# A change to a kernel

A Trainium2 kernel in raw Bass. Each change is traced through the code before it is run; then its result is given, and at the end why.

## The inputs

From the reference program:

~~~python
kernel_name = 'mk_seq_postln_d1_jaxref_r4_b46bf4'
~~~

The reference program's inputs, by name, type and shape:

~~~text
L0_attn_x: float32 [2, 2048, 256]
L0_attn_w_qkv: float32 [768, 256]
L0_attn_w_o: float32 [256, 256]
L0_attn_ln1_g: float32 [256]
L0_attn_ln1_b: float32 [256]
L0_attn_ln2_g: float32 [256]
L0_attn_ln2_b: float32 [256]
L0_attn_mlp_w1: float32 [1024, 256]
L0_attn_mlp_b1: float32 [1024]
L0_attn_mlp_w2: float32 [256, 1024]
L0_attn_mlp_b2: float32 [256]
L0_ffn_wqkv: float32 [2, 256, 1536]
L0_ffn_q_scale: float32 [2, 64]
L0_ffn_k_scale: float32 [2, 64]
L0_ffn_wo: float32 [2, 512, 256]
L0_ffn_ln_g: float32 [2, 256]
L0_ffn_ln_b: float32 [2, 256]
L0_ffn_w1: float32 [2, 256, 1364]
L0_ffn_b1: float32 [2, 1364]
L0_ffn_w2: float32 [2, 682, 256]
L0_ffn_b2: float32 [2, 256]
~~~

## The kernel

This version passes the check below. Parts that the changes do not touch are left out, as marked.

~~~python
from contextlib import ExitStack
import concourse.bass as bass
import numpy as np
from concourse import mybir
F32 = mybir.dt.float32
F32R = mybir.dt.float32r
I32 = mybir.dt.int32
ALU = mybir.AluOpType
ACT = mybir.ActivationFunctionType
AX = mybir.AxisListType
P = 128
B, SEQ, D = 2, 2048, 256
TOK = B * SEQ
NCH = TOK // P
U = 4
ITERS = NCH // U
KD = D // P
GT = 4 * P
NGRP = TOK // GT
LAYERS = 2
EPS = 1e-5
RING = 4
SPLIT = 8
VRING = 4
MASKED = -1.0e30
BIG = 3.0e38
class Attention:
    def __init__(self, heads, dim, rows, row_step):
        self.NH, self.DH = heads, dim
        self.NP = heads // 2
        self.R = rows
        self.RS = row_step
        self.HPT = P // row_step
        self.NT = heads // self.HPT
        self.OC = heads * dim
        self.KO = self.OC // P
        self.QKV = 3 * self.OC
        self.WCOLS = KD * self.QKV + self.KO * D
    def head(self, p, i):
        row, tiles = p % self.HPT, 2 * (p // self.HPT)
        return (tiles + i) * self.HPT + row
ATT_A = Attention(heads=16, dim=16, rows=48, row_step=64)
ATT_B = Attention(heads=8, dim=64, rows=64, row_step=64)
class Mlp:
    def __init__(self, hidden, gated, turns, z_banks, first_z_banks, early):
        self.H, self.gated = hidden, gated
        self.TURNS, self.Y = turns, turns[2:6]
        self.Z, self.FIRST_Z = z_banks, first_z_banks
        self.EARLY = early
        self.NF = -(-hidden // P)
        self.rows = [min(P, hidden - P * f) for f in range(self.NF)]
        self.FULL = hidden // P * P
        self.REST = hidden - self.FULL
        self.LAST = 64 + self.REST
        self.IN = 2 * self.FULL + self.LAST if gated else hidden
        self.WCOLS = KD * self.IN + self.NF * D
MLP_A = Mlp(4 * D, False, (0, 4, 5, 6, 7, 3), (1, 2), (0, 1), 4)
MLP_B = Mlp(int(D * 4 * 2 / 3), True, (0, 2, 6, 7, 1, 3), (4, 5), (0, 2), 2)
WA = max(ATT_A.WCOLS, ATT_B.WCOLS)
WM = max(MLP_A.WCOLS, MLP_B.WCOLS)
A_FIRST, A_LAST = -3, NCH + 2
def a_chunk(n):
    return 0 <= n < NCH
def a_batch_first(n):
    return n % (NCH // B) == 0
def a_keys(n):
    before, now = (n - 1) % 3, n % 3
    lo, hi = min(before, now), max(before, now)
    return slice(lo, hi + 1, hi - lo), (0 if now == lo else 1)
def a_round(i):
    return i // 4, i % 4
def a_steps():
    return [(s, r, 4 * s + r) for s in range(A_FIRST, A_LAST) for r in range(4)]
B_FIRST, B_LAST = -3, NCH + 2
def b_chunk(n):
    return 0 <= n < NCH
# ... lines 77 to 83 stand in the diff
    return n % 3 == 2
def b_extras(layer, n):
    return layer * (NCH - B) + (n + 1) - (n // (NCH // B) + 1)
def b_followed(n):
    return b_chunk(n + 1) and not b_batch_first(n + 1)
def b_rolls(layer, n):
    return sum(m % 3 == n % 3 and b_followed(m) for m in [*range(NCH)] * layer + [*range(n + 1)])
def b_columns(n):
    return slice(0 if b_batch_first(n) else -1, P)
def b_projected(n, part):
    return [(1, 2, 5), (3, 4, 6)][n][part] if n < 2 else 3 * n + (2, 1, 3)[part]
def b_steps():
    return range(B_FIRST, B_LAST)
def build(nc, io):
    x_state = nc.dram_tensor("x_state", ((LAYERS + 1) * TOK, D), F32, kind="Internal").ap()
    x_state_sh = nc.dram_tensor("x_state_sh", ((LAYERS + 1) * (TOK + P), P), F32, kind="Internal").ap()
    x_extra = nc.dram_tensor("x_extra", (LAYERS * NCH, 8, P), F32, kind="Internal").ap()
    x_mid = nc.dram_tensor("x_mid", (TOK, D), F32, kind="Internal").ap()
    x_mid_sh = nc.dram_tensor("x_mid_sh", (TOK + P, P), F32, kind="Internal").ap()
    ctx = ExitStack()
    with ctx:
        def sbuf(name, shape, dt=F32, at=ctx):
            return at.enter_context(nc.sbuf_tensor(name, shape, dt))
        def sem(name):
            return ctx.enter_context(nc.semaphore(name))
        psum = ctx.enter_context(nc.psum_tensor("psum", [P, 8, 512], F32))
        bank = [psum[:, i, :] for i in range(8)]
        work = bank[0:3]
        scores = bank[3:5]
        probs_t = bank[5:7]
        heads_out = bank[7]
        w_raw = sbuf("w_raw", [P, max(WA, WM)])
        wa_hi, wa_lo = sbuf("wa_hi", [P, WA], F32R), sbuf("wa_lo", [P, WA], F32R)
        wm_hi, wm_lo = sbuf("wm_hi", [P, WM], F32R), sbuf("wm_lo", [P, WM], F32R)
        ident = sbuf("ident", [P, P])
        zero_row = sbuf("zero_row", [P, 2, P])
        minus_half = sbuf("minus_half", [P, 16])
        vec_a = sbuf("vec_a", [P, 16])
        vec_b = sbuf("vec_b", [P, 16])
        row_b2 = sbuf("row_b2", [P, D])
        g_in = [sbuf(f"g_in{i}", [P, 4, 3, P]) for i in range(2)]
        g_z = sbuf("g_z", [P, 4, D])
        warm = sbuf("warm", [P, 1])
        f_stats = sbuf("f_stats", [P, 4, 6])
        f_mv = sbuf("f_mv", [P, 4, 2])
        f_ve = sbuf("f_ve", [P, 4])
        f_rstd = sbuf("f_rstd", [P, 4])
        g_stats = sbuf("g_stats", [P, 4, 6])
        g_mv = sbuf("g_mv", [P, 4, 2])
        g_ve = sbuf("g_ve", [P, 4])
        g_rstd = sbuf("g_rstd", [P, 4])
        g_h32 = sbuf("g_h32", [P, KD, GT])
        g_h_hi, g_h_lo = sbuf("g_h_hi", [P, KD, GT], F32R), sbuf("g_h_lo", [P, KD, GT], F32R)
        y_out = sbuf("y_out", [P, 2, D])
        x_in = sbuf("x_in", [P, U, 2, P])
        x_res = sbuf("x_res", [P, 2, D])
        b_h_hi, b_h_lo = sbuf("b_h_hi", [P, 2, D], F32R), sbuf("b_h_lo", [P, 2, D], F32R)
        h_hi, h_lo = b_h_hi[:, 0, :], b_h_lo[:, 0, :]
        a_o_hi, a_o_lo = b_h_hi[:, 1, :], b_h_lo[:, 1, :]
        mask = sbuf("mask", [P, 2 * P])
# ... lines 144 to 153 left out
        b_probs = sbuf("b_probs", [P, 2, 4, 1 + P], at=b_ctx)
        bp_now, bp_before = [sbuf(n, [P, 2, 4, P], at=b_ctx) for n in ("bp_now", "bp_before")]
        extra_t = sbuf("extra_t", [8, P], at=b_ctx)
# ... lines 157 to 215 left out
        SA = sems("a", """load0 load1 load2 load3 res0 res1 store0 store1 params phase_set
            ln_step ln_rstd z_ready xt_ready h32_ready h_hi h_lo
            projected v_copied qk_hi qk_lo stack_t kt_copied qt_copied
            scores_ready max_ready exp_ready pt_ready pt_copied select_ready pv_done head_copied
            out_steps o_ready o_hi o_lo y_ready""")
        SB = sems("b", """load0 load1 load2 load3 res0 res1 store0 store1 params
            xt_ready h_hi h_lo projected v_copied q_squared k_squared norm2_part norm2_ready rnorm_ready
            rope_ready q_parts k_parts q_rot k_rot qk_t kt_hi qt_hi kt_copied qt_copied
            scores_ready max_ready exp_ready pt_ready pt_copied select_ready extra_ready extra_copied extra_saved extra before_ready roll0 roll1 roll2 kt_twice pv_done
# ... lines 225 to 242 left out
        def sp_attention_a(sp):
# ... lines 244 to 253 left out
            sp.dma_start(ident[:], io["ident"]).then_inc(consts_loaded, 16)
# ... lines 255 to 280 left out
        def sp_attention(sp, layer, opening=False):
# ... lines 282 to 302 left out
            def save_extra(n):
                sp.wait_ge(S["extra_copied"], b_extras(layer, n))
                sp.dma_start(x_extra[g0 + n], extra_t[:]).then_inc(S["extra_saved"], 16)
# ... lines 306 to 350 left out
        def sp_mlp(sp, c, S, layer, opening=False):
# ... lines 352 to 451 left out
        def pe_attention_a(pe):
            c, S = ATT_A, SA
            W0, W1, W2, O = bank[0], bank[1], bank[2], bank[3]
# ... lines 455 to 458 left out
            def transpose_z(m):
# ... lines 460 to 464 left out
                for k in range(KD):
                    mm = nc.tensor.transpose(W2[:, k * P:k * P + P], z[:, k * P:k * P + P], ident[:])
# ... lines 467 to 486 left out
            def transpose_tiles(out, stack, half):
                src = stack[:].rearrange("p h s d -> p (h s d)").bitcast(F32)
                for i in range(4):
                    t = 4 * half + i
                    mm = nc.tensor.transpose(out[:, i * P:i * P + P], src[:, t * P:t * P + P], ident[:])
# ... lines 492 to 504 left out
            def scores(n, r):
# ... lines 506 to 509 left out
                if i >= 2:
                    pe.wait_ge(S["exp_ready"], i - 1)
                pair, now = a_keys(n)
                for j in range(2):
                    for b in range(2):
                        t, rows = 2 * r + j, slice(64 * b, 64 * b + 48)
                        out = bank[4 + 2 * (i % 2) + b][:, j * 256:j * 256 + 256].rearrange("p (a k) -> p a k", a=2)
# ... lines 517 to 522 left out
            def transpose_probs(i):
                n, r = a_round(i)
                pe.wait_ge(S["exp_ready"], i + 1)
# ... lines 526 to 533 left out
                for k in range(4):
                    mm = nc.tensor.transpose(W2[:, k * P:k * P + P], a_probs[:, i % 2, k, :], ident[:])
# ... lines 536 to 550 left out
            def transpose_heads(n):
# ... lines 552 to 555 left out
                for r in range(4):
                    mm = nc.tensor.transpose(W2[:, r * P:r * P + P], head_t[:, r * P:r * P + P], ident[:])
                mm.then_inc(S["out_steps"], 1)
            def transpose_o(n):
# ... lines 560 to 563 left out
                for k in range(KD):
                    mm = nc.tensor.transpose(W1[:, k * P:k * P + P], a_o[:, k * P:k * P + P], ident[:])
# ... lines 566 to 608 left out
            pe.wait_ge(S["exp_ready"], 4 * NCH)
# ... lines 610 to 616 left out
        def pe_attention(pe, layer, opening=False):
            c, S, g0 = ATT_B, SB, layer * NCH
            W0, W1, W2, O = bank[0], bank[2], bank[1], bank[3]
            mlp, behind = mlp_behind(layer)
            early = [bank[i] for i in mlp.Z]
# ... lines 622 to 625 left out
            def transpose_x(n):
                pe.wait_ge(S[f"load{n % U}"], b_load_count(layer, n))
                if n == 2:
                    pe.wait_ge(S["v_copied"], g0 + 1)
                    if layer > 0:
                        pe.wait_ge(behind["y_added"], 4 * NGRP * layer - 1)
                if n == 3:
                    pe.wait_ge(S["h_lo"], g0 + 3)
                if n > 3:
                    pe.wait_ge(S["v_copied"], g0 + n - 1)
                    pe.wait_ge(S["r_copied"], g0 + n - 3)
                src = x_in[:, n % U, :, :].rearrange("p a d -> p (a d)")
                out = early[0][:, n * D:n * D + D] if n < 2 else W2
                for k in range(KD):
                    mm = nc.tensor.transpose(out[:, k * P:k * P + P], src[:, k * P:k * P + P], ident[:])
                mm.then_inc(S["xt_ready"], 1)
            def project(n, part, out):
                for k in range(KD):
                    mm = product3(out[:], b_h_hi[:, n % 2, k * P:k * P + P], b_h_lo[:, n % 2, k * P:k * P + P],
                                  wqkv_hi[:, k, part * 512:part * 512 + 512], wqkv_lo[:, k, part * 512:part * 512 + 512],
                                  k == 0, k == KD - 1)
                mm.then_inc(S["projected"], 1)
            def project_q(n):
                if n == 0:
                    pe.wait_ge(wa_split, (layer + 2) * SPLIT)
                if n < 2:
                    pe.wait_ge(S["h_hi"], g0 + n + 1)
                    pe.wait_ge(S["h_lo"], g0 + n + 1)
                if n >= 2:
                    pe.wait_ge(S["qt_copied"], g0 + n - 1)
                project(n, 0, W0 if n else early[0])
            def project_k(n):
                if n >= 2:
                    pe.wait_ge(S["h_hi"], g0 + n + 1)
                    pe.wait_ge(S["h_lo"], g0 + n + 1)
                    pe.wait_ge(S["kt_copied"], g0 + n - 1)
                elif n == 1:
                    pe.wait_ge(S["k_squared"], g0 + 1)
                project(n, 1, W1 if n else early[1])
            def project_v(n):
                if n == 0:
                    pe.wait_ge(S["q_squared"], g0 + 1)
                elif n == 1:
                    pe.wait_ge(behind["y_added"], 4 * NGRP * max(layer, 1))
                else:
                    pe.wait_ge(S["h_lo"], g0 + min(n + 2, NCH))
                if n >= 3:
                    pe.wait_ge(S["r_copied"], g0 + n - 2)
                project(n, 2, (early[0], O, W2)[min(n, 2)])
            def transpose_rotated(n, i):
                pe.wait_ge(S[["q_rot", "k_rot"][i]], g0 + n + 1)
                pe.wait_ge(S[["q_squared", "k_squared"][i]], g0 + min(n + 2, NCH))
                out = (W0, W1)[i]
                for t in range(4):
                    mm = nc.tensor.transpose(out[:, t * P:t * P + P], rot[i][:, t * P:t * P + P], ident[:])
                mm.then_inc(S["qk_t"], 1)
            def scores(n, r):
                i = 2 * (g0 + n) + r
                if r == 0:
                    pe.wait_ge(S["kt_copied"], g0 + n + 1)
                    pe.wait_ge(S["qt_copied"], g0 + n + 1)
                    if n > 0 and b_twice(n - 1):
# ... lines 688 to 694 stand in the diff
                    t = 2 * r + j
                    outs = []
                    for b in range(2):
                        out = bank[4 + 2 * r + b][:, j * 256:j * 256 + 256].rearrange("p (a k) -> p a k", a=2)
                        outs.append(out[:, 1, :] if b_batch_first(n) else out)
                    for q, k, first, last in ((q_t_hi, k_t_hi, True, False), (q_t_hi, k_t_lo, False, False),
                                              (q_t_lo, k_t_hi, False, True)):
                        for b in range(2):
                            rows = slice(64 * b, 64 * b + 64)
                            mm = nc.tensor.matmul(outs[b], q[rows, t, :], k[rows, t, at, :], start=first, stop=last)
                mm.then_inc(S["scores_ready"], 1)
            def transpose_probs(n, r):
                i = 2 * (g0 + n) + r
                pe.wait_ge(S["exp_ready"], i + 1)
                for k in range(4):
                    mm = nc.tensor.transpose(bank[4 + 2 * r][:, k * P:k * P + P], b_probs[:, r, k, 1:1 + P], ident[:])
# ... lines 711 to 717 stand in the diff
                pe.wait_ge(S["select_ready"], i + 1)
                if r == 0:
                    pe.wait_ge(S["v_copied"], g0 + max(n + 1, 2))
                    if n > 0:
                        pe.wait_ge(S["o_scaled"], g0 + n)
                blocks = [(v_tok[n % 3], bp_now)]
                if not b_batch_first(n):
                    blocks.insert(0, (v_roll[(n - 1) % 2], bp_before))
                    pe.wait_ge(S["extra"], 16 * b_extras(layer, n))
                    pe.wait_ge(S[f"roll{(n - 1) % 3}"], 32 * b_rolls(layer, n - 1))
                for j in range(2):
                    t = 2 * r + j
                    for of, probs_of in blocks:
                        for b in range(2):
                            rows, h = slice(64 * b, 64 * b + 64), 2 * t + b
                            mm = nc.tensor.matmul(O[rows, t * P:t * P + P], of[:, h * 64:h * 64 + 64],
                                                  probs_of[:, r, 2 * b + j, :], start=(of is blocks[0][0]), stop=(of is blocks[-1][0]),
                                                  tile_position=(0, 64 * b))
                mm.then_inc(S["pv_done"], 1)
            def spread_inverse(n):
                pe.wait_ge(S["inv_wide"], g0 + n + 1)
                pe.wait_ge(S["v_copied"], g0 + min(n + 3, NCH))
                if n == NCH - 2:
                    pe.wait_ge(S["y_ready"], g0 + NCH - 3)
                if n == NCH - 1:
                    pe.wait_ge(S["r_copied"], g0 + n)
                for t in range(4):
                    mm = nc.tensor.transpose(W2[:, t * P:t * P + P], b_inv_wide[:, t * P:t * P + P], ident[:])
                mm.then_inc(S["inv_spread"], 1)
            def out_project(n):
                if n == NCH - 4:
                    pe.wait_ge(S["r_copied"], g0 + NCH - 2)
                elif n == NCH - 3:
                    pe.wait_ge(S["kt_copied"], g0 + NCH)
# ... lines 752 to 758 stand in the diff
                    mm = product3(bank[b_out(n)][:, 0:D], b_o_hi[:, k * P:k * P + P], b_o_lo[:, k * P:k * P + P],
                                  wo_hi[:, k, :], wo_lo[:, k, :], k == 0, k == c.KO - 1)
                mm.then_inc(S["wo_ready"], 1)
            if opening == 1:
                transpose_x(0)
                transpose_x(1)
                return
            if opening == 2:
                project_q(0)
                project_k(0)
                return
            if opening == 3:
                project_q(1)
                project_k(1)
                return
            for s in b_steps():
                if b_chunk(s):
                    scores(s, 0)
                    scores(s, 1)
                if b_chunk(s - 1):
                    values(s - 1, 0)
                    values(s - 1, 1)
                    spread_inverse(s - 1)
                if s == NCH + 1:
                    pe.wait_ge(S["pt_copied"], 2 * (g0 + NCH))
                    pe_mlp(pe, MLP_B, MB, layer, opening=1)
                if s == NCH - 1:
                    out_project(s - 2)
                if b_chunk(s + 2) and s + 2 > 1:
                    project_k(s + 2)
                if b_chunk(s) and s > 0:
                    transpose_probs(s, 0)
                if b_chunk(s + 2) and s + 2 > 1:
                    project_q(s + 2)
                if b_chunk(s + 3) and s + 3 > 2:
                    transpose_x(s + 3)
                if s == 0:
                    transpose_probs(s, 0)
                if s == NCH - 2:
                    out_project(s - 2)
                if b_chunk(s) and not b_batch_first(s):
                    transpose_extra(s)
                if b_chunk(s):
                    transpose_probs(s, 1)
                if s == NCH - 1:
                    pe.wait_ge(S["kt_copied"], g0 + NCH)
                    pe.wait_ge(S["qt_copied"], g0 + NCH)
                    pe.wait_ge(S["y_ready"], g0 + NCH - 2)
                    pe_mlp(pe, MLP_B, MB, layer, opening="z")
                if b_chunk(s + 1):
                    transpose_rotated(s + 1, 1)
                    transpose_rotated(s + 1, 0)
                if s == -1:
                    transpose_x(2)
                if b_chunk(s - 2) and s not in (NCH - 2, NCH - 1):
                    out_project(s - 2)
                if s == NCH:
                    pe_mlp(pe, MLP_B, MB, layer, opening=0)
                if b_chunk(s + 2):
                    project_v(s + 2)
# ... lines 819 to 821 left out
        def hidden_bank(c, f, part=0):
            return bank[c.TURNS[(2 * f + part if c.gated else f) % 6]]
        def z_bank(c, t, k):
            return bank[(c.FIRST_Z if t % NGRP == 0 else c.Z)[k]]
        B_LOWS = [("u_lo_dve", 1), ("u_lo_pool", 1), ("u_lo_dve", 2), ("u_lo_pool", 2), ("u_lo_pool", 3), ("u_lo_dve", 3)]
        def pe_mlp(pe, c, S, layer, opening=None):
# ... lines 828 to 831 left out
            y_banks = [[bank[i] for i in c.Y[0:2]], [bank[i] for i in c.Y[2:4]]]
            def transpose_z(t, banks):
                pe.wait_ge(S["z_ready"], t + 1)
                for k in range(KD):
                    for i in range(4):
                        mm = nc.tensor.transpose(bank[banks[k]][:, i * P:i * P + P], g_z[:, i, k * P:k * P + P], ident[:])
# ... lines 838 to 931 left out
        def dve_attention_a(v):
            c, S = ATT_A, SA
            W0, W1, W2 = bank[0], bank[1], bank[2]
# ... lines 935 to 1036 left out
        def dve_attention(v, layer, opening=False):
            c, S, g0 = ATT_B, SB, layer * NCH
            W0, W1, W2, O = bank[0], bank[2], bank[1], bank[3]
# ... lines 1040 to 1088 left out
                    nc.vector.copy_predicated(at[:, :, P:2 * P], not_yet[:].bitcast(I32).unsqueeze(1).to_broadcast([P, 4, P]),
                                              low[:].unsqueeze(2).to_broadcast([P, 4, P])).then_inc(S["max_ready"], 1)
                else:
                    nc.vector.copy_predicated(at[:, :, P + 1:2 * P],
                                              not_yet[:, 1:P].bitcast(I32).unsqueeze(1).to_broadcast([P, 4, P - 1]),
                                              at[:, :, 0:P - 1]).then_inc(S["max_ready"], 1)
                v.wait_ge(S["max_ready"], 3 * i + 1)
                nc.vector.tensor_reduce(top[:, r, :], at[:, :, P + b_columns(n).start:2 * P], AX.X, ALU.max).then_inc(
                    S["max_ready"], 1)
                v.wait_ge(S["max_ready"], 3 * i + 2)
                if r == 0:
                    v.wait_ge(S["rnorm_ready"], g0 + n + 1)
                nc.vector.scalar_tensor_tensor(neg_max[:, r, :].rearrange("p (b j) -> p b j", b=2),
                                               top[:, r, :].rearrange("p (b j) -> p b j", b=2), -1.0,
                                               rnorm[:, n % 3, 4 * r:4 * r + 4].rearrange("p (j b) -> p b j", b=2),
                                               ALU.mult, ALU.mult).then_inc(S["max_ready"], 1)
            def invert_sums(n):
                v.wait_ge(S["exp_ready"], 2 * (g0 + n) + 2)
                if g0 + n > 0:
                    v.wait_ge(S["inv_wide"], g0 + n)
                nc.vector.reciprocal(b_inv[:], row_sum[:, n % 2, :]).then_inc(S["inv_ready"], 1)
            def scale_o(n):
                v.wait_ge(S["r_copied"], g0 + n + 1)
                v.wait_ge(S["pv_done"], 2 * (g0 + n) + 2)
                if g0 + n > 0:
                    v.wait_ge(S["o_lo"], g0 + n)
                nc.vector.tensor_tensor(b_o[:], O[:], b_inv_t[:], ALU.mult).then_inc(S["o_scaled"], 1)
            def o_low(n):
                v.wait_ge(S["o_hi"], g0 + n + 1)
                if n > 0:
                    v.wait_ge(S["wo_ready"], g0 + n)
                nc.vector.tensor_tensor(b_o_lo[:], b_o[:], b_o_hi[:].bitcast(F32), ALU.subtract).then_inc(S["o_lo"], 1)
            def add_residual(n):
                v.wait_ge(S["wo_ready"], g0 + n + 1)
                v.wait_ge(S[f"res{n % 2}"], 16 * ((g0 + n) // 2 + 1))
                v.wait_ge(S[f"store{n % 2}"], 32 + 32 * ((g0 + n) // 2))
                nc.vector.tensor_tensor(y_out[:, n % 2, :], bank[b_out(n)][:, 0:D], x_res[:, n % 2, :], ALU.add).then_inc(S["y_ready"], 1)
            if opening == 1:
                v.wait_ge(S["h_hi"], g0 + 2)
                nc.vector.tensor_tensor(b_h_lo[:].rearrange("p n d -> p (n d)"), bank[mlp_behind(layer)[0].Z[0]][:],
                                        b_h_hi[:].rearrange("p n d -> p (n d)").bitcast(F32), ALU.subtract).then_inc(S["h_lo"], 2)
                return
            if opening == 2:
                norms(0, 1)
                norms(0, 0)
                rotate_q(0)
                rotate_first_k()
                return
            if opening == 3:
                norms(1, 1)
                scale_k(0)
                norms(1, 0)
                return
            if opening == 4:
                if layer == 0:
                    v.wait_ge(MA["f_sum"], NGRP)
                else:
                    v.wait_ge(MB["f_sum"], layer * NGRP)
                return
            for s in b_steps():
                if b_chunk(s):
                    maxima(s, 0)
                    maxima(s, 1)
                if s == NCH - 1:
                    dve_mlp(v, MLP_B, MB, layer, opening=0)
                    add_residual(s - 2)
                if b_chunk(s + 1) and s + 1 > 0:
                    rotate_q(s + 1)
                if s == 0:
                    scale_k(s + 1)
                    h_low(s + 3)
# ... lines 1160 to 1165 stand in the diff
                    dve_mlp(v, MLP_B, MB, layer, opening=1)
                    invert_sums(s)
                if s == NCH - 2:
# ... lines 1169 to 1176 stand in the diff
                    norms(s + 2, 0)
                if b_chunk(s) and s != NCH - 1:
                    invert_sums(s)
                if s == NCH - 1:
                    dve_mlp(v, MLP_B, MB, layer, opening=2)
                    dve_mlp(v, MLP_B, MB, layer, opening=3)
                if b_chunk(s + 1):
                    k_t_low(s + 1)
                    q_t_low(s + 1)
                if s == -1:
                    h_low(2)
                    dve_mlp(v, *mlp_behind(layer), None if layer == 0 else layer - 1, opening="finish_stats")
                if b_chunk(s - 2) and s not in (NCH - 2, NCH - 1):
                    add_residual(s - 2)
        def rotate(engine, i, n, done):
            x = qk[i][:, n % 2, :].rearrange("p (h d) -> p h d", d=64)
            half = 32
            def table(a, lo, hi):
                return rope[:, a, lo:hi].unsqueeze(1).to_broadcast([P, 8, hi - lo])
            engine.tensor_tensor(cos_part[i][:].rearrange("p (h d) -> p h d", d=64), x, table(2 * i, 0, 64),
                                 ALU.mult).then_inc(done, 1)
            s = squares[i][:, n % 2, :].rearrange("p (h d) -> p h d", d=64)
            engine.tensor_tensor(s[:, :, 0:half], x[:, :, half:64], table(2 * i + 1, 0, half), ALU.mult).then_inc(done, 1)
            engine.tensor_tensor(s[:, :, half:64], x[:, :, 0:half], table(2 * i + 1, half, 64), ALU.mult).then_inc(done, 1)
        def m_load_count(c, t, slot):
            per = 16 if c is MLP_A else 48
            return (t - slot) * (per // 2) + per
        def dve_mlp(v, c, S, layer, opening=None):
            vec = vec_a if c is MLP_A else vec_b
            g0c = 4 if c is MLP_A else 0
            def ln_in(slot, i):
                return g_in[slot][:, i, 0:2, :].rearrange("p a d -> p (a d)")
            def norm_stats(t, slot):
                v.wait_ge(S[f"load{slot}"], m_load_count(c, t, slot))
                for i in range(4):
                    ins = nc.vector.bn_stats(g_stats[:, i, :], ln_in(slot, i))
                ins.then_inc(S["stats"], 1)
                v.wait_ge(S["stats"], 3 * t + 1)
                for i in range(4):
                    ins = nc.vector.bn_aggr(g_mv[:, i, :], g_stats[:, i, :])
                ins.then_inc(S["stats"], 1)
                v.wait_ge(S["stats"], 3 * t + 2)
                nc.vector.tensor_scalar_add(g_ve[:], g_mv[:, :, 1], EPS).then_inc(S["stats"], 1)
            def normalize(t, slot):
                v.wait_ge(S["rstd"], t + 1)
                for i in range(4):
                    ins = nc.vector.tensor_scalar(g_z[:, i, :], ln_in(slot, i), g_mv[:, i, 0:1],
                                                  g_rstd[:, i:i + 1], ALU.subtract, ALU.mult)
                ins.then_inc(S["z_ready"], 1)
            def gain_bias(t):
                v.wait_ge(S["xt_ready"], t + 1)
                for k in range(KD):
                    nc.vector.tensor_scalar(g_h32[:, k, :], z_bank(c, t, k)[:], vec[:, g0c + k:g0c + k + 1],
                                            vec[:, g0c + 2 + k:g0c + 3 + k], ALU.mult, ALU.add).then_inc(S["h32_ready"], 1)
            def h_low(t):
                v.wait_ge(S["h_hi"], t + 1)
                nc.vector.tensor_tensor(g_h_lo[:, 1, :], g_h32[:, 1, :], g_h_hi[:, 1, :].bitcast(F32),
                                        ALU.subtract).then_inc(S["h_lo"], 1)
            def value(t, f):
                r = c.rows[f]
# ... lines 1237 to 1254 left out
            def add_product(t, slot, half):
# ... lines 1256 to 1260 left out
                for i in range(2 * half, 2 * half + 2):
                    y = bank[c.Y[i]]
# ... lines 1263 to 1367 left out
        def split_high(a, raw, hi, loaded, hi_done, cols, i, before):
            a.wait_ge(loaded, before * 16 + 16)
            at = piece(cols, i)
            nc.scalar.activation(hi[:, at], raw[:, at], ACT.Copy).then_inc(hi_done, 1)
        def act_attention_a(a):
            c, S = ATT_A, SA
            W0, W1, W2, O = bank[0], bank[1], bank[2], bank[3]
            def h_high(m):
# ... lines 1376 to 1378 left out
                nc.scalar.activation(h_hi, h32[:], ACT.Copy).then_inc(S["h_hi"], 1)
            def split_qk_high(n):
# ... lines 1381 to 1385 left out
                for i, scale, out in ((0, -c.DH ** -0.5, q_stack[:, :, 0:2, :]), (1, 1.0, k_stack[:, :, 0:3:2, :])):
                    src = W0[:, i * 256:i * 256 + 256].rearrange("p (h d) -> p h d", d=c.DH)
                    nc.scalar.activation(out, src.unsqueeze(2).to_broadcast([P, c.NH, 2, c.DH]), ACT.Copy,
                                         scale=scale).then_inc(S["qk_hi"], 1)
            def copy_v(n):
# ... lines 1391 to 1393 left out
                nc.scalar.activation(v_aug[:, n % VRING, :, 0:16], W1[:, 0:256].rearrange("p (h d) -> p h d", d=16),
                                     ACT.Copy).then_inc(S["v_copied"], 1)
            def copy_k_t(n, half):
# ... lines 1397 to 1399 left out
                nc.scalar.activation(k_t[:, 4 * half:4 * half + 4, n % 3, :], W0[:].rearrange("p (t q) -> p t q", q=P),
                                     ACT.Copy).then_inc(S["kt_copied"], 1)
            def exponentials(i):
# ... lines 1403 to 1407 left out
                for k in range(4):
                    b, j = k // 2, k % 2
                    at = j * 256 + now * P
                    ins = nc.scalar.activation(a_probs[:, i % 2, k, :], bank[4 + 2 * (i % 2) + b][:, at:at + P], ACT.Exp,
                                               bias=a_neg_max[:, n % 2, r, k:k + 1], scale=-1.0)
                ins.then_inc(S["exp_ready"], 1)
            def copy_probs(i):
# ... lines 1415 to 1418 left out
                nc.scalar.activation(p_now[:, r, :, :].rearrange("p h q -> p (h q)"), W2[:], ACT.Copy).then_inc(S["pt_copied"], 1)
            def copy_heads(n):
# ... lines 1421 to 1423 left out
                nc.scalar.activation(head_t, O[:], ACT.Copy).then_inc(S["head_copied"], 1)
            def o_high(n):
                a.wait_ge(S["out_steps"], 3 * n + 2)
                if n > 0:
                    a.wait_ge(S["out_steps"], 3 * n)
                nc.scalar.activation(a_o_hi, W1[:, 0:D], ACT.Copy).then_inc(S["o_hi"], 1)
            for s, r, i in a_steps():
# ... lines 1431 to 1442 left out
                if r == 0:
                    if a_chunk(s - 2):
                        o_high(s - 2)
# ... lines 1446 to 1453 left out
                if r == 3 and a_chunk(s + 2):
                    h_high(s + 2)
                if (s, r) == (NCH - 1, 3):
                    act_mlp(a, MLP_A, MA, None, opening=True)
        def act_attention(a, layer, opening=False):
            c, S, g0 = ATT_B, SB, layer * NCH
            W0, W1, W2 = bank[0], bank[2], bank[1]
            early = [bank[i] for i in mlp_behind(layer)[0].Z]
            def h_high(n):
                a.wait_ge(S["xt_ready"], g0 + n + 1)
                a.wait_ge(S["projected"], 3 * g0 + b_projected(n - 2, 2))
                nc.scalar.activation(b_h_hi[:, n % 2, :], W2[:, 0:D], ACT.Copy).then_inc(S["h_hi"], 1)
            def copy_qk(n, i):
                rotated, squared = (("q_rot", "q_squared"), ("k_parts", "k_squared"))[i]
                a.wait_ge(S["projected"], 3 * g0 + b_projected(n, i))
                if g0 + n >= 2:
                    a.wait_ge(S[rotated], (1, 4)[i] * (g0 + n - 1))
                src = (W0, W1)[i] if n else early[i]
                nc.scalar.activation(qk[i][:, n % 2, :], src[:], ACT.Copy)
                nc.scalar.activation(squares[i][:, n % 2, :], src[:], ACT.Square).then_inc(S[squared], 1)
            def copy_v(n):
                a.wait_ge(S["projected"], 3 * g0 + b_projected(n, 2))
                if n >= 3:
                    a.wait_ge(S["pv_done"], 2 * (g0 + n - 3) + 2)
                    if b_followed(n - 3):
                        a.wait_ge(S[f"roll{n % 3}"], 32 * b_rolls(layer, n - 3))
                nc.scalar.activation(v_tok[n % 3][:], (early[0], bank[3], W2)[min(n, 2)][:], ACT.Copy).then_inc(S["v_copied"], 1)
            def k_t_high(n):
                a.wait_ge(S["qk_t"], 2 * (g0 + n) + 1)
                if n >= 3:
                    a.wait_ge(S["scores_ready"], 2 * (g0 + n - 2) + 2)
                nc.scalar.activation(k_t_hi[:, :, b_slot(n), :], W1[:].rearrange("p (t q) -> p t q", q=P), ACT.Copy).then_inc(
                    S["kt_hi"], 1)
            def q_t_high(n):
                a.wait_ge(S["qk_t"], 2 * (g0 + n) + 2)
                if n >= 1:
                    a.wait_ge(S["scores_ready"], 2 * (g0 + n - 1) + 2)
                nc.scalar.activation(q_t_hi[:], W0[:].rearrange("p (t q) -> p t q", q=P), ACT.Copy).then_inc(S["qt_hi"], 1)
            def exponentials(n, r):
                i = 2 * (g0 + n) + r
                a.wait_ge(S["max_ready"], 3 * i + 3)
                if n > 0:
                    a.wait_ge(S["pt_ready"], i - 1)
                c0 = b_columns(n).start
                for b in range(2):
                    for j in range(2):
                        src = bank[4 + 2 * r + b][:, j * 256 + P + c0:j * 256 + 2 * P]
                        h = 4 * r + 2 * j + b
                        ins = nc.scalar.activation(b_probs[:, r, 2 * b + j, 1 + c0:1 + P], src, ACT.Exp,
                                                   bias=neg_max[:, r, 2 * b + j:2 * b + j + 1], scale=rnorm[:, n % 3, h:h + 1],
                                                   accum_out=row_sum[:, n % 2, h:h + 1])
                ins.then_inc(S["exp_ready"], 1)
            def copy_probs(n, r):
                i = 2 * (g0 + n) + r
                a.wait_ge(S["pt_ready"], i + 1)
                if n > 0:
                    a.wait_ge(S["pv_done"], i - 1)
                nc.scalar.activation(bp_now[:, r, :, :].rearrange("p k q -> p (k q)"), bank[4 + 2 * r][:], ACT.Copy).then_inc(
                    S["pt_copied"], 1)
            def copy_extra(n):
# ... lines 1514 to 1520 stand in the diff
                    a.wait_ge(zero_rows_stored, layer * 32 + 16)
                if g0 + n > 0:
                    a.wait_ge(S["inv_spread"], g0 + n)
                nc.scalar.activation(b_inv_wide[:].rearrange("p (h d) -> p h d", d=64),
                                     b_inv[:].unsqueeze(2).to_broadcast([P, 8, 64]), ACT.Copy).then_inc(S["inv_wide"], 1)
            def copy_spread(n):
                a.wait_ge(S["inv_spread"], g0 + n + 1)
                if g0 + n > 0:
                    a.wait_ge(S["o_scaled"], g0 + n)
                nc.scalar.activation(b_inv_t[:], W2[:], ACT.Copy).then_inc(S["r_copied"], 1)
            def o_high(n):
                a.wait_ge(S["o_scaled"], g0 + n + 1)
                if g0 + n > 0:
                    a.wait_ge(S["wo_ready"], g0 + n)
                nc.scalar.activation(b_o_hi[:], b_o[:], ACT.Copy).then_inc(S["o_hi"], 1)
            if opening == 1:
                a.wait_ge(S["xt_ready"], g0 + 2)
                nc.scalar.activation(b_h_hi[:].rearrange("p n d -> p (n d)"), early[0][:], ACT.Copy).then_inc(S["h_hi"], 2)
                return
            if opening == 2:
                if layer == 0:
                    a.wait_ge(MA["fin_ready"], NGRP - 1)
                else:
                    a.wait_ge(MB["fin_ready"], layer * NGRP - 1)
                copy_qk(0, 0)
                copy_qk(0, 1)
                copy_qk(1, 0)
                copy_qk(1, 1)
                nc.scalar.activation(warm[:], minus_half[:, 0:1], ACT.Exp)
                return
            for s in b_steps():
                if b_chunk(s + 1):
                    copy_v(s + 1)
                if b_chunk(s):
                    exponentials(s, 0)
                    exponentials(s, 1)
                if b_chunk(s - 1):
                    copy_spread(s - 1)
                if s == 0:
                    h_high(s + 3)
                if b_chunk(s):
                    copy_probs(s, 0)
# ... lines 1563 to 1570 stand in the diff
                    copy_probs(s, 1)
                if b_chunk(s + 3) and s + 3 > 3:
                    h_high(s + 3)
                if b_chunk(s + 1):
                    k_t_high(s + 1)
                    q_t_high(s + 1)
                if s == -1:
# ... lines 1578 to 1583 stand in the diff
                    split_high(a, w_raw, wm_hi, wm_loaded, wm_hi_done, MLP_B.WCOLS, (s - 4) // 2, layer + 1)
        def wa_pieces(layer, t):
            return range(2 * t - 2, 2 * t) if next_layer(layer) < LAYERS and 1 <= t <= SPLIT // 2 else ()
        def act_mlp(a, c, S, layer, opening=False):
            vec, b0 = (vec_a, 8) if c is MLP_A else (vec_b, 10)
            def h_high(t):
                a.wait_ge(S["h32_ready"], t * KD + KD)
                nc.scalar.activation(g_h_hi[:], g_h32[:], ACT.Copy).then_inc(S["h_hi"], 1)
            def gates(t, f):
                r = c.rows[f]
                if c.gated:
                    a.wait_ge(S["in_ready"], t * (2 * c.NF - 1) + 2 * f + 1)
                    if f >= RING:
                        a.wait_ge(S["hid_ready"], t * c.NF + (f - RING + 1))
                else:
                    a.wait_ge(S["in_ready"], t * c.NF + (f + 1))
                    if f >= RING:
                        a.wait_ge(S["u_lo_dve"], t * c.NF + (f - RING + 1))
                rows = slice(0, P) if r == P else slice(64, 64 + r)
                nc.scalar.activation(gate[f % RING][0:r, :], hidden_bank(c, f)[rows, :], ACT.Gelu,
                                     bias=vec[rows, b0 + f:b0 + f + 1]).then_inc(S["gate_ready"], 1)
            def high(t, f):
                r = c.rows[f]
                src = hid if c.gated else gate
                a.wait_ge(S["hid_ready"] if c.gated else S["gate_ready"], t * c.NF + (f + 1))
                nc.scalar.activation(u_hi[0:r, f, :], src[f % RING][0:r, :], ACT.Copy).then_inc(S["u_hi"], 1)
            def group(t, more, pieces):
                overlap = not more and next_layer(layer) < LAYERS
                if overlap:
                    act_attention(a, next_layer(layer), opening=1)
                gates(t, 0)
                for f in range(c.NF):
                    if f + 1 < c.NF:
                        gates(t, f + 1)
                    high(t, f)
                    if f < len(pieces):
                        split_high(a, w_raw, wa_hi, wa_loaded, wa_hi_done, ATT_B.WCOLS, pieces[f], 1 if layer is None else layer + 2)
                if more:
                    h_high(t + 1)
                if overlap:
                    act_attention(a, next_layer(layer), opening=2)
            base = 0 if layer is None else layer * NGRP
            if opening:
                h_high(base)
                return
            for t in range(NGRP):
                group(base + t, t + 1 < NGRP, wa_pieces(layer, t))
        @block.scalar
        def _(a):
            act_attention_a(a)
            act_mlp(a, MLP_A, MA, None)
            for layer in range(LAYERS):
                act_attention(a, layer)
                act_mlp(a, MLP_B, MB, layer)
        def pool_attention_a(pool):
            S = SA
            def inverse_std(m):
                pool.wait_ge(S["ln_step"], 3 * m + 3)
                if m > 0:
                    pool.wait_ge(S["z_ready"], m)
                nc.gpsimd.tensor_tensor(rstd[:], var_eps[:], minus_half[:, 0:1], ALU.pow).then_inc(S["ln_rstd"], 1)
# ... lines 1645 to 1673 left out
        def pool_attention(pool, layer, opening=False):
# ... lines 1675 to 1692 left out
            def inverse_norms(n):
                if n >= 3:
                    pool.wait_ge(S["k_rot"], g0 + n - 2)
                    pool.wait_ge(S["exp_ready"], 2 * (g0 + n - 2))
# ... lines 1697 to 1732 left out
        def pool_mlp(pool, c, S, layer, opening=None):
# ... lines 1734 to 1847 left out
def kernel(L0_attn_x, L0_attn_w_qkv, L0_attn_w_o, L0_attn_ln1_g, L0_attn_ln1_b, L0_attn_ln2_g, L0_attn_ln2_b,
# ... lines 1849 to 1860 left out
    data = {
# ... lines 1862 to 1878 left out
        "ident": np.eye(P, dtype=np.float32),
# ... lines 1880 to 1889 left out
~~~

## The check

Each version is built for the chip and then run in the instruction-level simulator with its race detector on. The run must end, and the outputs must be finite and agree with the reference within bounds. A version can fail by a data race, a semaphore race, a deadlock, NaN or inf, wrong values, a read of memory that it has not written, or a refusal by the build. The simulator fills memory that was never written with NaN and refuses most reads of bytes that still belong to an earlier tile. The race detector takes semaphore waits and drains, with what follows from them, as order. Queue order serves between TensorE's matmuls and transposes, except in the row-tile case below; on another engine it does not order a compute instruction's write after an earlier compute instruction's read, whatever the distance. It also counts as data races, when nothing orders them, two engines on one PSUM bank and 32-partition quadrant, reads included; two matmuls from different row tiles of one tiling mode into one bank and quadrant; and two Pool instructions in which different Q7 cores both read or both write the same 16 partitions, the cores being counted from each operand's start partition. A wait on an engine's compute instruction covers its earlier compute instructions. Most reads of SBUF or PSUM bytes last written under another tensor's name are refused, padding included.

## Change 1, to the kernel above

~~~diff
--- before.py
+++ after.py
@@ -77,7 +77,7 @@
 def b_batch_first(n):
     return n % (NCH // B) == 0
 def b_out(n):
-    return {NCH - 4: 1, NCH - 3: 2, NCH - 1: 4}.get(n, 5)
+    return {NCH - 4: 1, NCH - 3: 2, NCH - 2: 5, NCH - 1: 4}.get(n, 7)
 def b_slot(n):
     return 1 + n % 3
 def b_twice(n):
@@ -688,7 +688,7 @@
                         pe.wait_ge(S["kt_twice"], 32 * (layer * (NCH // 3) + n // 3))
                 if n > 0:
                     pe.wait_ge(S["pt_copied"], i - 1)
-                if n > 2 and r == 0:
+                if n > 2 and r == 1:
                     pe.wait_ge(S["y_ready"], g0 + n - 2)
                 at = b_slot(n) if b_batch_first(n) else slice(b_slot(n) - 1, b_slot(n) + 1)
                 for j in range(2):
@@ -711,7 +711,7 @@
                 mm.then_inc(S["pt_ready"], 1)
             def transpose_extra(n):
                 pe.wait_ge(S["exp_ready"], 2 * (g0 + n) + 2)
-                nc.tensor.transpose(bank[7][0:8, 0:P], b_probs[:, :, :, 0].rearrange("p r k -> p (r k)"), ident[:]).then_inc(
+                nc.tensor.transpose(bank[5][0:8, 0:P], b_probs[:, :, :, 0].rearrange("p r k -> p (r k)"), ident[:]).then_inc(
                     S["extra_ready"], 1)
             def values(n, r):
                 i = 2 * (g0 + n) + r
@@ -752,7 +752,7 @@
                 elif n == NCH - 1:
                     pe.wait_ge(S["pt_copied"], 2 * (g0 + NCH) - 1)
                 else:
-                    pe.wait_ge(S["exp_ready"], 2 * (g0 + min(n + 2, NCH - 1)) + 1)
+                    pe.wait_ge(S["exp_ready"], 2 * (g0 + min(n + 2, NCH - 1)) + 2)
                 pe.wait_ge(S["o_hi"], g0 + n + 1)
                 pe.wait_ge(S["o_lo"], g0 + n + 1)
                 for k in range(c.KO):
@@ -1160,6 +1160,8 @@
                     dve_mlp(v, *mlp_behind(layer), None if layer == 0 else layer - 1, opening="finish")
                 if b_chunk(s + 1) and s + 1 > 1:
                     scale_k(s + 1)
+                if b_chunk(s - 2):
+                    o_low(s - 2)
                 if b_chunk(s - 1):
                     scale_o(s - 1)
                 if s == NCH - 1:
@@ -1169,8 +1171,6 @@
                     add_residual(s - 2)
                 if b_chunk(s + 2) and s + 2 > 1:
                     norms(s + 2, 1)
-                if b_chunk(s - 1):
-                    o_low(s - 1)
                 if b_chunk(s + 3) and s + 3 > 3:
                     h_low(s + 3)
                 if b_chunk(s + 2) and s + 2 > 1:
@@ -1514,7 +1514,7 @@
                 a.wait_ge(S["extra_ready"], b_extras(layer, n))
                 if b_extras(layer, n) > 1:
                     a.wait_ge(S["extra_saved"], 16 * b_extras(layer, n) - 16)
-                nc.scalar.activation(extra_t[:], bank[7][0:8, 0:P], ACT.Copy).then_inc(S["extra_copied"], 1)
+                nc.scalar.activation(extra_t[:], bank[5][0:8, 0:P], ACT.Copy).then_inc(S["extra_copied"], 1)
             def widen_inverse(n):
                 a.wait_ge(S["inv_ready"], g0 + n + 1)
                 if n == 0:
@@ -1563,8 +1563,6 @@
                 if b_chunk(s + 2) and s + 2 > 1:
                     copy_qk(s + 2, 1)
                     copy_qk(s + 2, 0)
-                if b_chunk(s - 1):
-                    o_high(s - 1)
                 if b_chunk(s) and not b_batch_first(s):
                     copy_extra(s)
                 if b_chunk(s):
@@ -1578,6 +1576,8 @@
                     h_high(2)
                 if b_chunk(s):
                     widen_inverse(s)
+                if b_chunk(s - 1):
+                    o_high(s - 1)
                 if s == NCH - 1:
                     act_mlp(a, MLP_B, MB, layer, opening=True)
                 if 4 <= s < 4 + 2 * SPLIT and s % 2 == 0:
~~~

### Trace

1. The diff, hunk by hunk.
 - `b_out`: chunk 30 is named as bank 5, and the default moves from 5 to 7.
 - `scores`: the `y_ready` wait moves from r == 0 to r == 1.
 - `transpose_extra`: output moves from bank 7 to bank 5.
 - `out_project` else branch: the `exp_ready` count goes from +1 to +2.
 - DVE loop: `o_low(s - 2)` is added before `scale_o(s - 1)`.
 - DVE loop: `o_low(s - 1)` after `norms(s + 2, 1)` is removed.
 - `copy_extra`: source moves from bank 7 to bank 5.
 - ACT loop: `o_high(s - 1)` before `copy_extra(s)` is removed.
 - ACT loop: `o_high(s - 1)` is added after `widen_inverse(s)`.

2. Bank 7 as the output bank. `scores(n, r)` writes banks 4+2r and 5+2r, so bank 7 belongs to r = 1. Take n = 10. `out_project(10)` runs in PE step 12 and waits `exp_ready >= 2*12+2`, so `exponentials(12, 1)` has finished reading banks 6 and 7. The exponentials wait on `max_ready`, which covers the DVE readers. `transpose_probs(12, 1)` writes bank 6 only. The next writer of bank 7 is `scores(13, 1)`, which waits `y_ready >= g0+11`, the increment of `add_residual(10)`. Both moved counts match the new bank.

3. Bank 5 as the home of the extra row. `transpose_extra(n)` waits `exp_ready >= 2*(g0+n)+2`, so both exponentials of chunk n are past bank 5. Is `copy_extra(n)` finished before `scores(n+1, 0)` overwrites bank 5? Its `pt_copied >= i-1 = 2n+1` names `copy_probs(n, 0)`, which precedes `copy_extra(n)` on ACT, so that wait gives no cover. `scores(n+1, 0)` also waits `kt_copied >= g0+n+2`. ACT issues `k_t_high(n+1)` in step n after `copy_extra(n)`. The body of `k_t_low` is left out; the cover passes through `kt_hi` only if that body waits for it. Nothing printed contradicts this, and no fault is claimed here.

4. The exception rows at the end. `out_project(30)` uses bank 5 in PE step 32 and waits `o_hi >= g0+31`. `o_high(30)` is now in ACT step 31 after `copy_extra(31)`, and chunk 31 is not batch-first, so that read of bank 5 is covered. Its `exp_ready` count is `2*(g0+31)+2`, the last exponential of the layer. Chunks 28, 29 and 31 keep banks 1, 2 and 4.

5. ACT order. In step s, `o_high(s-1)` waits `o_scaled >= g0+s` from `scale_o(s-1)`, and `wo_ready >= g0+s-1` from `out_project(s-2)` in PE step s. Before it, `widen_inverse(s)` waits for `invert_sums(s)` in the same DVE step. At s = 12, `out_project(10)` needs `o_lo >= 11`, from DVE `o_low(10)` in step 12, which needs `o_hi >= 11` from `o_high(10)` in ACT step 11. That chain runs backward only, so a middle trip moves on.

6. DVE order in an ordinary step. With s = 12, `o_low(10)` waits `o_hi >= 11` and `wo_ready >= 10`; `out_project(9)` in PE step 11 gives the latter. Then `scale_o(11)` overwrites `b_o` after `o_lo >= 11`, which that `o_low(10)` has just produced. The residual `add_residual(10)` stands at the end of the step, after `o_low(10)`. First trip: at s = 1 `scale_o(0)` needs no `o_lo` when g0 = 0; at s = 2 `o_low(0)` precedes `scale_o(1)`. Both close.

7. DVE order in the special steps. At s = 30 the hunk's context places `add_residual(s - 2)` under `if s == NCH - 2:`, after `scale_o(s - 1)` and hence after the new `o_low(28)`. That one is satisfied: PE step 30 runs `out_project(28)`, which needs `o_lo >= 29`.

 At s = 31 the position differs. The lines are `if s == NCH - 1:`, `dve_mlp(v, MLP_B, MB, layer, opening=0)`, `add_residual(s - 2)`, standing right after `maxima(s, 1)` and before the new `o_low(s - 2)`. Does `add_residual(29)` need something that only the later line gives?
 - `add_residual(29)` begins with `v.wait_ge(S["wo_ready"], g0 + n + 1)`, in layer 0 a count of 30.
 - `wo_ready` is incremented once per `out_project`. Chunks 0 to 28 give 29, so `out_project(29)` must run.
 - `out_project(29)` is in PE step 31 and waits `pe.wait_ge(S["o_lo"], g0 + n + 1)`, a count of 30.
 - The printed producer of `o_lo` is `o_low`, once per chunk. By the end of DVE step 30, `o_low(0)` to `o_low(28)` have run: 29.
 - The thirtieth is `o_low(29)`, in DVE step 31, behind `add_residual(29)` on the same queue.

8. Could the removed line have hidden this, and can anything bypass the queue? In the old order, `o_low(s - 1)` at s = 30 ran `o_low(29)` in step 30, a step ahead of the residual. That lead is gone. The Trainium skill states that VectorE's queue is strict FIFO, so the waiting `add_residual(29)` holds `o_low(29)` behind it. `out_project(29)` stands on the PE queue at step 31 and does not pass its own wait. The cycle is DVE `wo_ready` 30, PE `o_lo` 30, DVE behind itself. It depends on no timing and is reached in layer 0.

9. Weighing. Up to chunk 28 the moved banks and counts are ordered by the printed waits, with `copy_extra` against the next `scores` resting on the `k_t_low` body that is left out. A race there is only a possibility, while the cycle at s = 31 is certain on every schedule. The forecast is a run that stops with VectorE waiting on `wo_ready` and TensorE on `o_lo`.

Verdict before the run: it deadlocks (chance of passing: 3 in 100).

### Result

The version deadlocked.

~~~text
DeadlockException: Deadlock detected!
simulate(): machine quiescent with 45 timeline(s) still parked — deadlock:
  core 0 I-10876: parked on SemWait { wait: SyncWait { sync_type: semaphore, id: 198, ant_name: Some("b_o_lo"), wait_mode: sem_ge_imm, wait_value: Some(30), wait_reg: None }, receive_overhead_ns: 29 }
  core 0 I-10896:
~~~

## Trying a fix

Step 7 found this fault: the message's `b_o_lo` with wait value 30 is `out_project(29)` in layer 0, and the second line is cut. `o_low(29)` must precede `add_residual(29)` at s = 31, without running twice. The other steps already have `o_low` ahead of their residual.

~~~diff
--- before.py
+++ after.py
@@ -1152,4 +1152,5 @@
                 if s == NCH - 1:
                     dve_mlp(v, MLP_B, MB, layer, opening=0)
+                    o_low(s - 2)
                     add_residual(s - 2)
                 if b_chunk(s + 1) and s + 1 > 0:
@@ -1161,5 +1162,5 @@
                 if b_chunk(s + 1) and s + 1 > 1:
                     scale_k(s + 1)
-                if b_chunk(s - 2):
+                if b_chunk(s - 2) and s != NCH - 1:
                     o_low(s - 2)
                 if b_chunk(s - 1):
~~~

At s = 31 `o_low(29)` needs `o_hi` 30 from ACT step 30 and `wo_ready` 29 from PE step 30, so both arrive and `out_project(29)` proceeds. Each chunk still gets one `o_lo` increment, chunk 29's before `scale_o(30)`. The remaining risk is a race hidden by the deadlock. A pass is the likelier outcome. Chance of passing: 84 in 100.

The patched version passed the check.

The pass confirms that the deadlock is gone and that no race was reported; the patched version was not run on a chip. The patch cures the fault: `o_low(29)` still runs a step later than before the change, only earlier within DVE step 31, so no part of the change is given up. The two hunks are one move. The forecast's word on `k_t_low` was a guess at left-out lines, and the pass does not show which wait gives that cover.

## Why change 1 failed

The deciding rule comes from the Trainium skill's pages on the engines: VectorE is strict FIFO, so an instruction whose wait is not met holds all those behind it. The kernel before the change ran `o_low(29)` at s = 30, a step ahead of the early residual. The semaphore cycle is in the code itself and would therefore hang a chip too (not run there).

The trace in hindsight. The forecast was right, by the real cause. Step 7 decided it with its count of `o_lo` increments, and step 8 supplied the queue rule; both hold. Step 3 rested on left-out lines, the body of `k_t_low`. The patched version keeps bank 5 for the extra row and the same `scores` waits, and no race was reported there, so that doubt is settled for the checker only.

To carry over. When a producer is moved a loop step later on a strict-FIFO queue, check every step with an order of its own, such as the last ones here, where a consumer issued early on the same queue may now stand ahead of it and wait, through another engine, on its increment.
